# A change to a kernel

A Trainium2 kernel in raw Bass. Each change is traced through the code before it is run; then its result is given, and at the end why.

## The inputs

From the reference program:

~~~python
kernel_name = 'mk_macaron_d4_jaxref_r8_22bfd1'
~~~

The reference program's inputs, by name, type and shape:

~~~text
L0_attn_x: float32 [4, 1024, 128]
L0_attn_qkv_w: float32 [128, 384]
L0_attn_qkv_b: float32 [384]
L0_attn_out_w: float32 [128, 128]
L0_attn_out_b: float32 [128]
L0_attn_g_attn: float32 [128]
L0_attn_b_attn: float32 [128]
L0_attn_g1: float32 [128]
L0_attn_b1: float32 [128]
L0_attn_g2: float32 [128]
L0_attn_b2: float32 [128]
L0_attn_w_ctx: float32 [128, 128]
L0_attn_w_x: float32 [128, 128]
L0_attn_b_inl: float32 [128]
L0_attn_ff_w1: float32 [128, 512]
L0_attn_ff_b1: float32 [512]
L0_attn_ff_w2: float32 [512, 128]
L0_attn_ff_b2: float32 [128]
L0_ffn_w_gate: float32 [352, 128]
L0_ffn_w_up: float32 [352, 128]
L0_ffn_w_down: float32 [128, 352]
L1_attn_W_qkv: float32 [128, 384]
L1_attn_b_qkv: float32 [384]
L1_attn_W_out: float32 [128, 128]
L1_attn_b_out: float32 [128]
L1_ffn_gate_w: float32 [8, 128]
L1_ffn_gate_up_proj: float32 [8, 1024, 128]
L1_ffn_down_proj: float32 [8, 128, 512]
L2_attn_W_qkv: float32 [128, 384]
L2_attn_W_out: float32 [128, 128]
L2_ffn_shared_w1: float32 [512, 128]
L2_ffn_shared_w2: float32 [128, 512]
L2_ffn_experts_w1: float32 [8, 512, 128]
L2_ffn_experts_w2: float32 [8, 128, 512]
L2_ffn_gate_w: float32 [8, 128]
L3_attn_Wq: float32 [128, 128]
L3_attn_Wk: float32 [128, 128]
L3_attn_Wv: float32 [128, 128]
L3_attn_Wo: float32 [128, 128]
L3_ffn_w1_w: float32 [512, 128]
L3_ffn_w1_s: float32 [512]
L3_ffn_w2_w: float32 [512, 128]
L3_ffn_w2_s: float32 [512]
L3_ffn_h1_w: float32 [512, 512]
L3_ffn_h1_s: float32 [512]
L3_ffn_h2_w: float32 [512, 512]
L3_ffn_h2_s: float32 [512]
L3_ffn_w3_w: float32 [128, 512]
L3_ffn_w3_s: float32 [128]
~~~

## The kernel

This version passes the check below. Parts that the changes do not touch are left out, as marked.

~~~python
import itertools
from contextlib import ExitStack, contextmanager
import numpy as np
import concourse.bass as bass
from concourse import mybir
F32 = mybir.dt.float32
BF16 = mybir.dt.bfloat16
U32 = mybir.dt.uint32
F32R = mybir.dt.float32r
ALU = mybir.AluOpType
ACT = mybir.ActivationFunctionType
AX = mybir.AxisListType
P = 128
BATCH, SEQ = 4, 1024
TILES = BATCH * SEQ // P
CT = 4
CW = CT * P
CHUNKS = TILES // CT
HEADS, HD = 16, 8
# ... lines 20 to 22 left out
class Stage:
# ... lines 24 to 26 left out
    def sem(self, name):
        s = self.counters.enter_context(self.nc.semaphore(f"{self.name}_{name}"))
        self.sems.append(s)
        return s
    def sb(self, name, shape, dt=F32):
        return self.stack.enter_context(self.nc.sbuf_tensor(f"{self.name}_{name}", shape, dt))
# ... lines 33 to 46 left out
        for before in USED:
# ... lines 48 to 51 left out
        self.eng, self.sem, self.at = eng, sem, 0
    def start(self, value):
        self.base, self.at = value, 0
# ... lines 55 to 76 left out
class Front:
# ... lines 78 to 112 left out
    def turn(self, pe, c, u, source=None):
# ... lines 114 to 121 left out
    def ready(self, pe, c):
        pe.wait_ge(self.s_copied, c + 2)
TOPK, EXPERTS = 2, 8
# ... lines 125 to 127 left out
PAIRED = TILES * TOPK
# ... lines 129 to 131 left out
class Routes:
    def __init__(self, sb):
        widths = (P, SLOTS, SLOTS, TILES, 64, P, EXPERTS * TILES, 1)
        self.table = sb("route_table", [P, sum(widths)])
        ends = list(itertools.accumulate(widths))
        self.before, self.slot, self.trash, self.steps, self.lower, self.lane, self.inside, self.token = (
            self.table[:, e - w:e] for e, w in zip(ends, widths))
# ... lines 139 to 143 left out
def sparse_stage(nc, g, name, parts, w_all, w_down, gate_w, gated, lines, room, xrows, ys, loaded, prefetch=None):
    st = Stage(nc, name)
# ... lines 146 to 148 left out
    T, E = TILES, EXPERTS
# ... lines 150 to 152 left out
    both = lines[:, 0:4 * TOPK * CW].rearrange("p (c r k n) -> p c r k n", c=4, r=TOPK, k=CT)
    R, YB = (8, 4) if gated else (24, 4)
# ... lines 155 to 179 left out
    diff = st.sb("diff", [P, T])
    fall = st.sb("fall", [P, T])
    share = st.sb("share", [P, T])
    weight = st.sb("weight", [P, TOPK, T])
# ... lines 184 to 197 left out
    bank = [st.ps(f"bank{i}") for i in range(8)]
# ... lines 199 to 208 left out
        st.sem(n) for n in ("x_turned", "x_hi", "x_lo", "gate", "up", "silu", "h", "h_turned", "h_copied", "down", "y"))
    s_yl = [st.sem(f"y_loaded{i}") for i in range(4)]
    s_first, s_pair, s_sum = st.sem("cells_first"), st.sem("pair"), st.sem("sum")
    s_row, s_sc = g.s_row[R], g.s_scattered
# ... lines 213 to 217 left out
    UNITS = 4 * CHUNKS if shared else 0
    EARLY, CHOOSING, PLACING, ASIDE = ((2, 4, 6), 3, 3, 1) if shared else ((), 0, 0, 0)
    BEFORE = len(EARLY) + CHOOSING + PLACING + ASIDE * (GROUPS_T * TOPK - 1)
    with st.block() as block:
        @block.sync
        def _(sp):
            for part, t in zip(parts, (up_hi, up_lo)):
                for f in range(halves):
                    cols = slice(f * W, (f + 1) * W)
                    sp.dma_start(t[:, cols], part[:, cols]).then_inc(s_wl, 16)
# ... lines 228 to 236 left out
            for c in range(CHUNKS):
# ... lines 238 to 240 left out
                for rank in range(TOPK):
                    sp.dma_start(both[:, c % 4, rank], src[:, rank]).then_inc(s_yl[c % 4], 16)
        @block.gpsimd
        def _(p):
# ... lines 245 to 252 left out
            p.tensor_tensor(fall[:], g.inv_e[:, 0:1].to_broadcast([P, T]), diff[:], ALU.pow).then_inc(s_fall, 1)
            def gather(s):
                if s >= R:
                    p.wait_ge(s_xt, s - R + 1)
                p.indirect_dma_start(xr[:, s % R, :], None, xrows, bass.IndirectOffsetOnAxis(ap=rowi[:, s:s + 1], axis=0)).then_inc(s_row[s % R], 16)
# ... lines 258 to 271 left out
        def _(pe):
            def turn(c):
# ... lines 274 to 286 left out
            units = iter(range(UNITS))
# ... lines 288 to 331 left out
            def turn_x(s):
                pe.wait_ge(s_row[s % R], rows0[s % R] + 16 * (s // R + 1))
# ... lines 334 to 337 left out
            def up(s):
# ... lines 339 to 342 left out
                for half, out in ((0, A), (1, B))[:halves]:
                    mm = product(pe, out[s % 2][:], (x_hi[:, s % 2, :], x_lo[:, s % 2, :]),
                                 [t[:, half * W:(half + 1) * W][:, bass.ds(at[s], HID)] for t in (up_hi, up_lo)])
                    mm.then_inc(s_up if half == halves - 1 else s_gate, 1)
# ... lines 347 to 375 left out
        def _(a):
            units = iter(range(UNITS))
# ... lines 378 to 423 left out
        def _(v):
            link = Chain(v, s_chain)
            wide = [P, T, E]
# ... lines 427 to 443 left out
            def add(c):
                v.wait_ge(s_sdn, 4 * (c + 1))
                xt = tile_of(g.x, c * CT, CT)
                v.scalar_tensor_tensor(xt, ps_d[c][:].rearrange("p (k n) -> p k n", k=CT), 0.5, xt, ALU.mult, ALU.add).then_inc(s_sadd, 1)
# ... lines 448 to 565 left out
def ffn3_stage(nc, g, name, w, parts, loaded):
    st = Stage(nc, name)
# ... lines 568 to 590 left out
    with st.block() as block:
        @block.sync
        def _(sp):
            at = 0
            for n, s_got in zip(names, (s_wld[0], s_wld[0], s_wld[1], s_wld[2])):
                width = halves[n][0].shape[1]
                for k in range(2):
                    sp.dma_start(halves[n][k][:], parts[k][:, at:at + width]).then_inc(s_got, 16)
# ... lines 599 to 608 left out
        def _(pe):
# ... lines 610 to 613 left out
            def pair(c, u, j):
# ... lines 615 to 621 left out
                product(pe, pairs[1][:], [half[:, cut] for half in halves["f3_w2"]], x).then_inc(s_up, 1)
# ... lines 623 to 756 left out
def linear_stage(nc, g, name, w, tables, q_scale, floor, loaded):
    st = Stage(nc, name)
    f = Front(st, g)
    rope = tables is not None
    wide = [P, CT, HEADS, HD]
    HALF = HD // 2
    last = CHUNKS - 1
# ... lines 764 to 769 left out
        st.ps(n) for n in ("ps_q", "ps_qs", "ps_k", "ps_v", "ps_kv", "ps_end", "ps_den"))
# ... lines 771 to 773 left out
        st.sem(n) for n in ("ones", "q_parts", "q_turned", "k_parts", "k_turned", "qf", "kf", "cut", "den", "o", "x"))
    def heads(ap):
        return ap.rearrange("p (t h d) -> p t h d", t=CT, d=HD)
    with st.block() as block:
        @block.vector
        def _(v):
# ... lines 780 to 785 left out
            def turn_k(c, u):
# ... lines 787 to 789 left out
                v.tensor_tensor(heads(k1[:, u, :]), k, cos, ALU.mult).then_inc(s_kp, 1)
# ... lines 791 to 817 left out
            def add(c):
                v.wait_ge(s_out, c + 1)
                xt = tile_of(g.x, c * CT, CT)
                v.tensor_tensor(xt, ps_end[:].rearrange("p (t n) -> p t n", n=P), xt, ALU.add).then_inc(s_x, 1)
# ... lines 822 to 967 left out
    def largest(self, v, src, r, rows=P, nb=None):
# ... lines 969 to 971 left out
    def scaled(self, v, r, rows=P, nb=None):
# ... lines 973 to 975 left out
    def inverted(self, v, rows=P, nb=None):
        nb = nb or self.nb
        self.mv.mark("inverse", v.reciprocal(self.inverse[0:rows, 0:nb], self.scale[0:rows, 0:nb]))
    def scales(self, v, src, r, rows=P, nb=None):
# ... lines 980 to 982 left out
    def divide(self, p, src, r, rows=P, nb=None):
# ... lines 984 to 988 left out
    def round(self, v, r, rows=P, nb=None):
# ... lines 990 to 998 left out
    def back(self, p, dst, r, rows=P, nb=None):
# ... lines 1000 to 1011 left out
def start_stage(nc, g, d, w_up, w_down, s_first, s_x):
    st = Stage(nc, "fp4w")
# ... lines 1014 to 1017 left out
    bank = [st.ps(f"bank{i}") for i in range(3)]
    s_raw, s_down, s_clear, s_vec, s_q, s_turned, s_copied, s_ident, s_set = (
        st.sem(n) for n in ("raw", "raw_down", "clear", "vec", "q", "turned", "copied", "ident", "set"))
    tails = FFN0 - 2 * P
    turns = [(w_up, f * FFN0 + at, rows, (2 * f + k) * P if k < 2 else (4 + f) * P)
             for f in range(2) for k, (at, rows) in enumerate(FFN0_CUTS)]
    with st.block() as block:
        @block.sync
        def _(sp):
# ... lines 1027 to 1036 left out
            sp.dma_start(g.mask_f[:], d["mask"][:, 1]).then_inc(s_first, 16)
            sp.dma_start(g.behind[:, CW - P:CW], d["mask"][:, 0]).then_inc(s_first, 16)
# ... lines 1039 to 1041 left out
        def _(v):
# ... lines 1043 to 1050 left out
            def blocks(lo, hi):
# ... lines 1052 to 1054 left out
                def wide(t):
                    return t[:, bl].unsqueeze(2).to_broadcast([P, (hi - lo) // BLOCK, BLOCK])
                a, b = v_[:, cols], magic[:, cols]
                link.then(v.tensor_reduce(amax[:, bl], cut(raw), AX.X, ALU.max, apply_absolute_value=True))
                link.then(v.tensor_scalar(scale[:, bl], amax[:, bl], 1.0 / 6.0, 1e-12, ALU.mult, ALU.max))
                link.then(v.reciprocal(inverse[:, bl], scale[:, bl]))
                link.then(v.tensor_tensor(cut(v_), cut(raw), wide(inverse), ALU.mult))
# ... lines 1062 to 1065 left out
                v.tensor_tensor(cut(q), cut(v_), wide(scale), ALU.mult).then_inc(s_q, 1)
# ... lines 1067 to 1077 left out
            v.tensor_copy(g.mask[:], g.mask_f[:]).then_inc(s_set, 1)
        @block.tensor
        def _(pe):
            pe.wait_ge(s_ident, 16)
            pe.wait_ge(s_q, 1)
            for i, (_, _, rows, at) in enumerate(turns):
                if i >= 3:
                    pe.wait_ge(s_copied, i - 2)
                pe.transpose(bank[i % 3][:, 0:rows], q[0:rows, at:at + P], g.ident[0:rows, 0:rows]).then_inc(s_turned, 1)
            pe.wait_ge(s_q, 2)
            for k, (at, rows) in enumerate(FFN0_CUTS):
                pe.wait_ge(s_copied, 4 + k)
                pe.transpose(bank[k % 3][0:rows, 0:P], q[:, WIDE + at:WIDE + at + rows], g.ident[:]).then_inc(s_turned, 1)
        @block.scalar
        def _(a):
            for i, (dst, to, rows, _) in enumerate(turns):
                a.wait_ge(s_turned, i + 1)
                a.copy(dst[:, to:to + rows], bank[i % 3][:, 0:rows]).then_inc(s_copied, 1)
            for k, (at, rows) in enumerate(FFN0_CUTS):
                a.wait_ge(s_turned, 7 + k)
                a.copy(w_down[0:rows, k, :], bank[k % 3][0:rows, 0:P]).then_inc(s_copied, 1)
def ffn0_stage(nc, g, name, w_up, w_down, prefetch=None):
    st = Stage(nc, name, prefetch)
# ... lines 1101 to 1113 left out
        st.sem(n) for n in ("up", "silu", "h", "h_turned", "h_copied", "down_tile", "down", "summed", "zeroed"))
    last = CHUNKS - 1
    def blocks(ap):
        return ap.rearrange("p t (b k) -> p (t b) k", k=BLOCK)
    with st.block() as block:
# ... lines 1119 to 1163 left out
            def add(c):
                v.wait_ge(s_down, c + 1)
                xt = tile_of(g.x, c * CT, CT)
                v.scalar_tensor_tensor(xt, ps_d[:].rearrange("p (t n) -> p t n", n=P), 0.5, xt, ALU.mult, ALU.add).then_inc(s_sum, 1)
# ... lines 1168 to 1239 left out
        def _(pe):
            pe.sem_inc(f.s_turned, 2)
            pe.sem_inc(s_ht, 2)
            def turn(c):
                if c <= last:
                    fx.wait_done(pe, c)
                    f.turn(pe, c, c % 2, xq)
            def up(c, t):
                if c > last:
                    return
                f.ready(pe, c)
# ... lines 1251 to 1254 left out
            def down(c, t):
# ... lines 1256 to 1258 left out
                for k, (_, rows) in enumerate(FFN0_CUTS):
# ... lines 1260 to 1272 left out
            turn(0)
            up(0, 0)
            up(0, 1)
            turn(1)
# ... lines 1277 to 1280 left out
            turn(2)
            for c in range(CHUNKS):
# ... lines 1283 to 1287 left out
                turn(c + 3)
# ... lines 1289 to 1319 left out
class Steps:
# ... lines 1321 to 1326 left out
    def done(self, name, ins):
# ... lines 1328 to 1330 left out
    def wait(self, eng, b, name):
        eng.wait_ge(self.sem, (b + 1) * self.per + self.names.index(name) + 1)
    def wait_before(self, eng, b, name):
        eng.wait_ge(self.sem, b * self.per + self.names.index(name) + 1)
class Norm:
# ... lines 1336 to 1343 left out
    def statistics(self, v, tiles, r, u):
        for k, t in enumerate(tiles):
# ... lines 1346 to 1357 left out
    def apply(self, v, tiles, dst, r, u):
        v.wait_ge(self.s_rstd, r + 1)
        for k, t in enumerate(tiles):
            last = v.tensor_scalar(dst[k], t, self.mv[:, u, k, 0:1], self.rstd[:, u, k:k + 1], ALU.subtract, ALU.mult)
        return last
def qkv_stage(nc, g, name, w, affine, q_parts, k_parts, values, loaded):
    st = Stage(nc, name)
# ... lines 1365 to 1369 left out
    bank = [st.ps(n) for n in ("ps_q", "ps_k")]
    ps_v = st.ps("ps_v")
    last = CHUNKS - 1
    s_up, s_first, s_rest, s_second, s_third = ([st.sem(f"{n}_{x}") for x in "qk"] for n in ("up", "first", "rest", "second", "third"))
    s_vup, s_vout, s_ones, s_once = (st.sem(n) for n in ("v_up", "v_out", "ones", "once"))
    s_stored = [st.sem(f"stored{u}") for u in range(2)]
    with st.block() as block:
        @block.sync
        def _(sp):
            for c in range(CHUNKS):
                for side, dst in enumerate((q_parts, k_parts)):
# ... lines 1381 to 1402 left out
        def _(v):
# ... lines 1404 to 1439 left out
            for c in range(CHUNKS):
# ... lines 1441 to 1445 left out
                for side, b in enumerate(("bq", "bk")):
                    v.wait_ge(s_first[side], c + 1)
                    v.scalar_tensor_tensor(rest[:, u, side, :], bank[side][:], w[b], parts[:, u, side, 0, :],
# ... lines 1449 to 1460 left out
        def _(pe):
            pe.sem_inc(f.s_turned, 2)
            f.turn(pe, 0, 0, xn2)
            f.turn(pe, 1, 1, xn2)
            for sem, n in loaded:
                pe.wait_ge(sem, n)
            for c in range(CHUNKS):
                u = c % 2
                f.ready(pe, c)
                for side, n in enumerate("qk"):
                    if c:
                        pe.wait_ge(s_rest[side], c)
                    pe.matmul(bank[side][:], w[n], f.xT[:, u, :], start=True, stop=True).then_inc(s_up[side], 1)
# ... lines 1474 to 1479 left out
                if c + 2 <= last:
                    f.turn(pe, c + 2, u, xn2)
        @block.scalar
        def _(a):
# ... lines 1484 to 1489 left out
            for c in range(CHUNKS):
# ... lines 1491 to 1493 left out
                for side, b in enumerate(("bq", "bk")):
                    a.wait_ge(s_up[side], c + 1)
                    a.activation(parts[:, u, side, 0, :], bank[side][:], ACT.Identity, bias=w[b]).then_inc(s_first[side], 1)
# ... lines 1497 to 1505 left out
GH = 4
GROUPS = HEADS // GH
TPB = SEQ // P
CUT = 512
def core_stage(nc, g, name, causal, q_parts, k_parts, m_dram, k_sb, values, att, weights=()):
    st = Stage(nc, name)
    HALF = P // 2
    PAIRED = GH // 2
    N = BATCH * GROUPS
    q_sb = st.sb("q_sb", [P, GROUPS, PAIRED, SEQ], BF16)
    k_neg = st.sb("k_neg", [P, 2, PAIRED, CW], BF16)
    junk = st.sb("junk", [P, 3, CW], BF16)
    over = st.sb("over", [P, 2, 2, CW])
# ... lines 1519 to 1525 stand in the diff
    rec = st.sb("rec", [P, 2, CT, GH])
    w_raw, w_hi, w_lo = (st.sb(f"w_{n}", [P, 2, CUT]) if weights else None for n in ("raw", "hi", "lo"))
    s_wraw, s_wput = g.s_wraw, g.s_wput
    s_whi, s_wlo = st.sem("w_hi"), st.sem("w_lo")
    one = [st.ps(f"one{i}") for i in range(3)]
    two = [st.ps(f"two{i}", (P, 2, CW)) for i in range(2)]
    ps_o = st.ps("ps_o")
    units = list(itertools.product(range(PAIRED), range(TPB)))
    steps = []
    for c in range(2):
        for j in range((c + 1) * CT if causal else TPB):
            steps.append((c, j, max(0, j * P - c * CW) if causal else 0, causal and j >= c * CT))
# ... lines 1538 to 1548 stand in the diff
        qt = units[u][1]
        if folded(n, u):
# ... lines 1551 to 1631 stand in the diff
    nth, count, ring, wide = {}, {}, [], []
# ... lines 1633 to 1639 stand in the diff
    bank = {e: i % len(one) for i, e in enumerate(ring)}
    earlier = {e: ring[i - len(one)] if i >= len(one) else None for i, e in enumerate(ring)}
    spot = {e: i for i, e in enumerate(wide)}
    last_first = {}
    for e in events:
        if e[0] == "first":
            last_first[e[1], e[2]] = last_first[e[1]] = nth[e] + 1
    place = {e: i for i, e in enumerate(events)}
    diffs = [e for e in wide if e[0] == "diff"]
    first_diff = {n: min(spot[e] for e in diffs if e[1] == n) for n in range(N)}
    last_diff = {n: max(spot[e] for e in diffs if e[1] == n) for n in range(N)}
    assert all(place["first", *b[1:3], 1] < place[a] for a, b in zip(diffs[2:], diffs))
    def fetched(n):
        return 16 * (LOADS + (LOADS + 2) * (n // GROUPS))
    (s_first, s_read, s_row, s_rowT, s_left, s_neg, s_mst, s_mld, s_filled, s_wide, s_weighed, s_moved, s_turned, s_normed, s_rec, s_vals,
     s_zero, s_ones, s_low, s_knegs) = (
        st.sem(n) for n in ("first", "first_read", "row", "row_turned", "left", "neg", "m_stored", "m_loaded", "filled", "wide", "weighed", "moved",
                            "turned", "normed", "recip", "vals", "zero", "ones", "low", "k_neg"))
# ... lines 1658 to 1660 left out
    def fetch_rows(eng, side, n):
        b, hq = divmod(n, GROUPS)
        dst, src = ((q_sb, q_parts), (k_sb, k_parts))[side]
        for r, pair in enumerate(PAIRS):
            rows = src[pair[side], hq * GH * HD:(hq + 1) * GH * HD, b * SEQ:(b + 1) * SEQ].rearrange("(h y d) t -> y d h t", y=2, d=HD)
# ... lines 1666 to 1668 left out
    with st.block() as block:
        @block.sync
        def _(sp):
            def load(n):
                hq = n % GROUPS
                if n >= GROUPS:
                    sp.wait_ge(s_filled, spot["second", n - GROUPS, N2 - 1, 1] + 1)
# ... lines 1676 to 1685 left out
            def maxima(n):
# ... lines 1687 to 1696 left out
            maxima(0)
            for n in range(N):
                if n + 3 < N:
                    load(n + 3)
                if n + 1 < N:
                    maxima(n + 1)
        @block.gpsimd
        def _(p):
# ... lines 1705 to 1714 left out
            def copy(n):
                b, hq = divmod(n, GROUPS)
                if n >= 2:
                    p.wait_ge(s_weighed, (n - 1) * N2)
                p.tensor_copy(vals[:, hq % 2, :, :, 0:HD + 1],
                              values[:, b * TPB:(b + 1) * TPB, hq * GH:(hq + 1) * GH, :]).then_inc(s_vals, 1)
# ... lines 1721 to 1723 left out
            def cut(n):
                _, first, second, w = weights[n]
# ... lines 1726 to 1733 left out
                p.dma_start(first, hi).then_inc(s_wput[n % 2], 16)
                p.dma_start(second, lo).then_inc(s_wput[n % 2], 16)
# ... lines 1736 to 1740 left out
            share = -(-len(weights) // N)
            for n in range(N):
                copy(n)
                if n + 1 < N:
                    turn_sign(n + 1)
                for w in range(n * share, min((n + 1) * share, len(weights))):
                    cut(w)
            for n in range(min(2, len(weights))):
                p.wait_ge(s_wput[n], 32 * len(range(n, len(weights), 2)))
        @block.tensor
        def _(pe):
            def wait_bank(e):
                old = earlier[e]
                if old is None:
# ... lines 1755 to 1765 stand in the diff
                    pair, qt = units[k]
                    side, width, kc = tiles(n, k)[i]
                    rows, _ = lane(side)
                    if k == i == 0:
                        pe.wait_ge(s_loaded[hq], fetched(n))
# ... lines 1771 to 1776 stand in the diff
                    if spot[e] == first_diff[n]:
# ... lines 1778 to 1799 stand in the diff
                    if k == 0 and i == 0:
                        pe.wait_ge(s_mld, (n + 1) * 32)
                    if spot[e] >= 2:
                        pe.wait_ge(s_wide, spot[e] - 1)
# ... lines 1804 to 1814 stand in the diff
                    if k == 0:
                        pe.wait_ge(s_vals, n + 1)
                    if j == 0 and 2 * n + c >= 1:
                        pe.wait_ge(s_moved, 2 * n + c)
                    for h in range(GH):
# ... lines 1820 to 1831 stand in the diff
                a.wait_ge(s_ones, n + 1)
                fetch_rows(a, 1, n)
            for e in events:
                what, n, k, i = e
                if what == "second":
                    off, step = steps[k][2], n * N2 + k
                    a.wait_ge(s_filled, spot[e] + 1)
                    if step >= 2:
                        a.wait_ge(s_weighed, step - 1)
                    a.activation(pr[:, k % 2, i, :, off:CW], two[spot[e] % 2][:, :, off:CW], ACT.Exp, scale=HD ** -0.5).then_inc(s_wide, 1)
                elif what == "diff":
                    w = half(units[k][1])
# ... lines 1844 to 1847 left out
                elif what == "move":
                    a.wait_ge(s_weighed, n * N2 + ends[k] + 1)
# ... lines 1850 to 1852 left out
        @block.vector
        def _(v):
            for hq in range(GROUPS):
                v.memset(k_sb[:, hq].bitcast(F32), TWO_ONES).then_inc(s_ones, 1)
            v.memset(mx[:], -3.0e38).then_inc(s_low, 1)
            v.wait_ge(s_low, 1)
            for e in events:
                what, n, k, i = e
                b, hq = divmod(n, GROUPS)
# ... lines 1862 to 1868 stand in the diff
                        if i == 0:
                            v.wait_ge(s_wide, spot["diff", n, k, 0] + 1)
                        v.tensor_tensor_reduce(junk[:, bank[e], 0:width], scores, over[:, nth["diff", n, k, 0] % 2, side, 0:width], 1.0, -3.0e38,
                                               ALU.add, ALU.max, at).then_inc(s_read, 1)
                    elif causal and (kc + 1) * CW >= (qt + 1) * P:
                        v.tensor_tensor_reduce(junk[:, bank[e], 0:width], scores, g.behind[:, CW - width:CW], 1.0, -3.0e38,
                                               ALU.add, ALU.max, at).then_inc(s_read, 1)
                    else:
# ... lines 1877 to 1888 stand in the diff
                    v.wait_ge(s_left, n + 1)
# ... lines 1890 to 1898 stand in the diff
                                    .rearrange("p t (h d) -> p t h d", d=HD), heads[:, :, :, 0:HD],
                                    rec[:, k].unsqueeze(3).to_broadcast([P, CT, GH, HD]), ALU.mult).then_inc(s_normed, 1)
def project_stage(nc, g, name, att, w_out, b_out, prefetch=None):
    st = Stage(nc, name, prefetch)
    taken = st.sb("taken", [P, 2, CT, P])
    aT = st.sb("aT", [P, 2, CW])
    y = st.sb("y", [P, 2, CT, P])
    ps_t = [st.ps(f"ps_t{i}") for i in range(2)]
    ps_o = [st.ps(f"ps_o{i}") for i in range(2)]
    s_taken, s_turned, s_copied, s_up, s_y, s_summed = (st.sem(n) for n in ("taken", "turned", "copied", "up", "y", "summed"))
    with st.block() as block:
# ... lines 1910 to 1916 left out
        def _(pe):
            pe.sem_inc(s_turned, 2)
            def turn(c, u):
# ... lines 1920 to 1924 left out
            turn(0, 0)
            def body(c, u, last):
                if not last:
                    turn(c + 1, 1 - u)
# ... lines 1929 to 1955 left out
def finish0_stage(nc, g, name, att, w):
    ITERS, DT, FT = 8, 0.1, 4
    st = Stage(nc, name)
    n0, n1, n2 = (Norm(st, g, n) for n in ("norm0", "norm1", "norm2"))
    S, D, E, F = ([st.ps(f"{n}{a}") for a in range(2)] for n in "SDEF")
    z = st.sb("z", [P, 3, 2, CT, P])
    zn, zh = st.sb("zn", [P, 2, CT, P]), st.sb("zh", [P, 2, CT, P])
    aT, cT, first, qT, uT, hT = (st.sb(n, [P, 2, CW]) for n in ("aT", "cT", "t_first", "qT", "uT", "hT"))
# ... lines 1964 to 1969 left out
    (s_set, s_marked, s_ta, s_c, s_cx, s_op, s_tz, s_u, s_ts, s_th, s_f1, s_f2) = (
        st.sem(n) for n in ("set", "marked", "turn_att", "c_up", "ctx_up", "out_up", "turn_z", "u_up", "turn_s", "turn_h", "f1", "f2"))
    (s_at, s_ct, s_cc, s_so, s_t0, s_tanh, s_seed, s_ht, s_sf, s_gelu) = (
        st.sem(n) for n in ("aT", "cT", "ctx", "out_seed", "t_first", "tanh", "seed", "hT", "ff_seed", "gelu"))
    (s_z, s_z2, s_zn, s_t, s_q, s_z3, s_hn, s_y, s_x) = (
        st.sem(n) for n in ("z", "z2", "zn", "t", "q", "z3", "hn", "y", "x"))
    def tiles(t):
        return [t[:, k, :] for k in range(CT)]
# ... lines 1978 to 1987 left out
    def state(i, a):
        return tT[:, a, i % 2, :] if i else first[:, a, :]
# ... lines 1990 to 1992 left out
    with st.block() as block:
# ... lines 1994 to 2006 left out
        def _(pe):
# ... lines 2008 to 2070 left out
            for bank in S + E:
                mm = pe.matmul(bank[:], w["x"], w["ff1"], start=True, stop=True)
            mm.then_inc(s_marked, 1)
            pe.wait_ge(s_set, 3)
            for b in rounds:
                tail, ahead = has(b - 1), has(b + 1)
                for i in range(ITERS):
# ... lines 2078 to 2080 left out
                    if i == 0:
                        if tail:
                            turn_s(b - 1)
                        if ahead:
                            turn_att(b + 1)
                    if i == 1 and ahead:
                        context(b + 1)
                    if i == 2 and ahead:
# ... lines 2089 to 2091 left out
                    if i == 4:
                        if ahead:
# ... lines 2094 to 2100 left out
                    if i == 7:
                        if ahead:
# ... lines 2103 to 2106 left out
        def _(s):
# ... lines 2108 to 2122 left out
            def start(n):
                for a in two:
                    s.wait_ge(s_tz, at(n, a))
                    s.activation(first[:, a, :], F[a][:], ACT.Identity, bias=b1[:], scale=g1[:]).then_inc(s_t0, 1)
# ... lines 2127 to 2151 left out
            for b in rounds:
                tail, ahead = has(b - 1), has(b + 1)
                for i in range(ITERS):
# ... lines 2155 to 2159 left out
                    if i == 0 and ahead:
                        copy_att(b + 1)
                    if i == 1 and ahead:
                        copy_c(b + 1)
                    if i == 2 and ahead:
# ... lines 2165 to 2171 left out
                    if i == 7 and ahead:
# ... lines 2173 to 2176 left out
        def _(v):
# ... lines 2178 to 2185 left out
            def normal(n):
                for a in two:
                    n0.apply(v, rows(n, a), tiles(z[:, n % 3, a]), at(n, a) - 1, a).then_inc(s_z, 1)
            def attended(n):
                for a in two:
# ... lines 2191 to 2195 left out
                    n1.statistics(v, tiles(zz), at(n, a) - 1, a)
            def start(n):
                for a in two:
                    n1.apply(v, tiles(z[:, n % 3, a]), tiles(zn[:, a]), at(n, a) - 1, a).then_inc(s_zn, 1)
            def move(b, i, a):
# ... lines 2201 to 2205 left out
                before, scale = (qT[:, a, :], 1.0 - DT) if i else (first[:, a, :], 1.0 - DT * DT)
                v.scalar_tensor_tensor(state(i + 1, a), before, scale, uT[:, a, :], ALU.mult, ALU.add).then_inc(s_t, 1)
            def reach(b, i, a):
                v.wait_ge(s_t, scanned(b, i, a))
                ahead = (1.0 + (1.0 - DT) - DT * DT) / (1.0 - DT)
                v.scalar_tensor_tensor(qT[:, a, :], state(i + 1, a), ahead, state(i, a), ALU.mult, ALU.subtract).then_inc(s_q, 1)
            def moved(p, a):
# ... lines 2213 to 2216 left out
                n2.statistics(v, tiles(zz), at(p, a) - 1, a)
            def hidden(p):
                for a in two:
                    n2.apply(v, tiles(z[:, p % 3, a]), tiles(zh[:, a]), at(p, a) - 1, a).then_inc(s_hn, 1)
# ... lines 2221 to 2227 left out
            for b in rounds:
                tail, ahead = has(b - 1), has(b + 1)
                for i in range(ITERS):
                    if has(b):
                        for a in two:
                            move(b, i, a)
                            if i < ITERS - 1:
                                reach(b, i, a)
                    if i == 0:
                        if ahead:
# ... lines 2238 to 2240 left out
                    if i == 1 and tail:
                        moved(b - 1, 0)
                    if i == 2 and tail:
                        moved(b - 1, 1)
                    if i == 3 and tail:
                        hidden(b - 1)
                    if i == 3 and ahead:
                        normal(b + 1)
                    if i == 5 and ahead:
                        attended(b + 1)
                    if i == 6 and ahead:
# ... lines 2252 to 2256 left out
def build(nc, d, out):
    g = Globals()
    with ExitStack() as stack:
        def sb(name, shape, dt=F32):
            return stack.enter_context(nc.sbuf_tensor(name, shape, dt))
# ... lines 2262 to 2271 left out
        g.mask = sb("mask", [P, P], BF16)
        g.mask_k = g.mask[:]
# ... lines 2274 to 2288 left out
        g.s_row = {n: [sem(f"row{n}_{i}") for i in range(n)] for n in (8, 24)}
        g.s_scattered = [sem(f"scattered{i}") for i in range(4)]
        g.s_wraw, g.s_wput = ([sem(f"w_{n}{i}") for i in range(2)] for n in ("raw", "put"))
# ... lines 2292 to 2303 left out
        at = 6400
        pairs3 = []
        for n in ("f3_w3", "f3_scale", "a3_qkv", "a3_out"):
            w = d[n].shape[1]
            o3[n] = g.ar1[:, at:at + w]
            pairs3.append((o3[n], d[n]))
# ... lines 2310 to 2312 left out
        pairs3.append((o3["f3_s3"], d["f3_s3"].to_broadcast([P, P])))
        def parts(n, width):
            return [nc.dram_tensor(f"{n}_{half}", (P, width), F32).ap() for half in ("hi", "lo")]
        f3 = [(n, d[n].shape[1]) for n in ("f3_w1", "f3_w2", "f3_h1", "f3_h2")]
        F3 = sum(w for _, w in f3)
        m1_parts, m2_parts, f3_parts = parts("m1", d["m1_up"].shape[1]), parts("m2", d["m2_up"].shape[1]), parts("f3", F3)
        weights = []
        for names, to in ((["m1_up"], m1_parts), (["m2_up"], m2_parts), ([n for n, _ in f3], f3_parts)):
            done = 0
            for n in names:
                for c in range(0, d[n].shape[1], CUT):
                    w = min(CUT, d[n].shape[1] - c)
                    weights.append((d[n][:, c:c + w], *(half[:, done + c:done + c + w] for half in to), w))
                done += d[n].shape[1]
# ... lines 2327 to 2330 left out
        w_a2 = {n: a2[:, k * P:(k + 1) * P] for k, n in enumerate(("q", "qs", "k", "ks", "v", "out"))}
        tables = {"cosT": rope_T[:, 0:SEQ], "sinT": rope_T[:, SEQ:2 * SEQ], "cos": rope_t[:, 0], "sin": rope_t[:, 1]}
        w_a3 = {n: o3["a3_qkv"][:, k * P:(k + 1) * P] for k, n in enumerate("qkv")} | {"out": o3["a3_out"]}
# ... lines 2334 to 2348 left out
        cut0 = {n: a0[:, k * P:(k + 1) * P] for k, n in enumerate(("q", "k", "v", "out", "ctx", "x"))}
        col = {n: col0[:, k:k + 1] for k, n in enumerate(("bq", "bk", "b_out_col", "g_attn", "b_attn", "g1", "b1", "g2", "b2", "b_inl"))}
        w_a0 = cut0 | col | {"bv": row0[:, 0], "b_out": row0[:, 1], "ff_b2": row0[:, 2], "ff1": a0[:, 6 * P:10 * P],
                             "ff2": a0[:, 10 * P:14 * P].rearrange("p (k n) -> p k n", k=4), "ff_b1": col0[:, 10:14]}
        w_a1 = {n: a1[:, k * P:(k + 1) * P] for k, n in enumerate(("q", "k", "v", "out"))}
        w_a1 |= {"bq": col1[:, 0:1], "bk": col1[:, 1:2], "bv": row1[:, 0], "b_out": row1[:, 1]}
        k_sb = g.ar1[:, 0:4096].bitcast(BF16).rearrange("p (g h t) -> p g h t", g=GROUPS, h=GH // 2)
        values = g.ar1[:, 8192:12800].rearrange("p (t h m) -> p t h m", t=TILES, h=HEADS)
        q_parts, k_parts = (nc.dram_tensor(n, (3, P, TILES * P), BF16).ap() for n in ("q_parts", "k_parts"))
        m_dram = nc.dram_tensor("maxima", (BATCH * GROUPS, 3, GH * SEQ), BF16).ap()
# ... lines 2359 to 2361 left out
        def later(layer, pairs):
            return lambda sp: loads(sp, layer, pairs)
        start_stage(nc, g, d, w0_up, w0_down, s_first, s_x)
        ffn0_stage(nc, g, "ffn0_first", w0_up, w0_down, later("a0", pairs0))
# ... lines 2366 to 2368 left out
        ffn0_stage(nc, g, "ffn0_second", w0_up, w0_down, later("l1", pairs1))
# ... lines 2370 to 2372 left out
        project_stage(nc, g, "project1", att, w_a1["out"], w_a1["b_out"], later("l1", pairs1))
# ... lines 2374 to 2381 left out
        st = Stage(nc, "end")
# ... lines 2383 to 2453 left out
~~~

## The check

Each version is built for the chip and then run in the instruction-level simulator with its race detector on. The run must end, and the outputs must be finite and agree with the reference within bounds. A version can fail by a data race, a semaphore race, a deadlock, NaN or inf, wrong values, a read of memory that it has not written, or a refusal by the build. The simulator fills memory that was never written with NaN and refuses most reads of bytes that still belong to an earlier tile.

## Change 1, to the kernel above

~~~diff
--- before.py
+++ after.py
@@ -1519,7 +1519,7 @@
     pr = st.sb("pr", [P, 2, 2, 2, CW])
     vals = st.sb("vals", [P, 2, TPB, GH, 32])
     oT = st.sb("oT", [P, 2, CW])
-    mx = st.sb("mx", [P, GH * TPB, 2])
+    mx = st.sb("mx", [P, 2, GH * TPB, 2])
     mrow = st.sb("mrow", [P, GH * TPB])
     left = st.sb("left", [GH * TPB, P])
     nm = st.sb("nm", [GH * TPB, 3, P], BF16)
@@ -1538,11 +1538,12 @@
     N2 = len(steps)
     ends = [max(k for k, s in enumerate(steps) if s[0] == c) for c in range(2)]
     HEAD = HEAD_UNITS[causal]
+    NOTE, PIPE, REACH, WEIGH_LEAD = 60, 170, 12, -300
     def folded(n, u):
         pair, qt = units[u]
         if n == 0 or n == 1 and u < HEAD:
             return 2 <= u and (qt > 0 or not causal)
-        return qt >= TPB - 2 if causal else u % 4 == 3
+        return qt == TPB - 1 if causal else u % 4 == 3
     def half(qt):
         return (qt + 1) * P // 2 if causal else CW
     def tiles(n, u):
@@ -1551,81 +1552,127 @@
             return [(side, half(qt), 0) for side in range(2)]
         keys = (qt + 1) * P if causal else SEQ
         return [(side, min(CW, keys - kc * CW), kc) for kc in range(-(-keys // CW)) for side in range(2)]
-    def cost(n, u, width):
-        return width + 84
     def order():
-        items = []
+        firsts = {n: [("first", n, u, i) for u in range(len(units)) for i in range(len(tiles(n, u)))] for n in range(N)}
+        todo = []
         for n in range(N):
-            for u in range(len(units)):
-                items += [("first", n, u, i, cost(n, u, w)) for i, (_, w, _) in enumerate(tiles(n, u))]
-            items += [("rows", n, 0, 0, 250), ("gap", n, 0, 0, 350), ("maxima", n, 0, 0, 900)]
-        cuts = []
-        for n in range(N):
-            m = min(n + 1, N - 1)
-            if n + 1 < N:
-                cuts.append(max(i for i, e in enumerate(items) if e[1] == m and (e[2] < HEAD and e[0] == "first")) + 1)
-        cuts.append(len(items))
-        heads = [max(i for i, e in enumerate(items) if e[1] == n and e[0] == "maxima") + 1 for n in range(N)]
-        stops = [max(cuts[n], heads[n]) for n in range(N)]
-        events, done = [], set()
-        def fold(e, ahead):
-            n, u = e[1], e[2]
-            if e[0] == "first" and folded(n, u) and (n, u) not in done:
-                done.add((n, u))
-                events.append(("diff", n, u, 0))
-        def put(e):
-            if e[0] != "gap":
-                fold(e, 0)
-                events.append(e[:4])
-        fill = items[:stops[0]]
-        for i, e in enumerate(fill):
-            for later in fill[i:i + 3]:
-                fold(later, 0)
-            put(e)
-        weight = [2 * (CW - off) + 120 for _, _, off, _ in steps]
-        slots = []
-        for n in range(N):
-            mine = items[stops[n]:stops[n + 1]] if n + 1 < N else []
-            total, full = sum(weight), sum(e[4] for e in mine)
-            spent, reach = 0, 0.0
-            for k in range(N2):
-                for part in range(4):
-                    reach += weight[k] / 4 / total * full
-                    now = []
-                    while mine and (spent + mine[0][4] / 2 <= reach or k == N2 - 1 and part == 3):
-                        spent += mine[0][4]
-                        now.append(mine.pop(0))
-                    slots.append(now)
-        moved = None
-        for j in range(N * N2 + 1):
-            n, k = divmod(j, N2)
-            mine = slots[4 * j:4 * j + 4] or [[]] * 4
-            if n < N:
-                events.append(("second", n, k, 0))
-                for e in mine[0]:
-                    put(e)
-                events.append(("second", n, k, 1))
-            for e in mine[1]:
-                put(e)
-            if j:
-                b, i = divmod(j - 1, N2)
-                events.append(("weigh", b, i, 0))
-                if i in ends:
-                    events.append(("move", b, ends.index(i), 0))
-            for e in mine[2]:
-                put(e)
-            if moved is not None:
-                events.append(("out", *moved, 0))
-                moved = None
-            if j and i in ends:
-                moved = (b, ends.index(i))
-            for e in mine[3]:
-                put(e)
-            for later in slots[4 * j + 8:4 * j + 12]:
-                for e in later:
-                    fold(e, 2)
-        if moved is not None:
-            events.append(("out", *moved, 0))
+            late = firsts[n + 1][:4] if n + 1 < N else []
+            early = firsts[n][4:] if n else firsts[n]
+            todo += [*early, ("rows", n, 0, 0), *late[:2], ("turn", n, 0, 0), *late[2:], ("split", n, 0, 0)]
+        plain = [e for e in todo if e[0] == "first" and folded(e[1], e[2]) and e[3] == 0]
+        events, at, free = [], {"pe": 0, "act": 0, "dve": 0}, {}
+        ring, wide, done = [], [], {}
+        first = second = weigh = diff = 0
+        moves, norms = [], []
+        span = [CW - off for _, _, off, _ in steps]
+        def ring_free():
+            return done[ring[-3]] if len(ring) >= 3 else 0
+        def wide_free():
+            return done[wide[-2]] if len(wide) >= 2 else 0
+        def act(ready, cost):
+            at["act"] = max(at["act"], ready) + cost
+            return at["act"]
+        def dve(ready, cost):
+            at["dve"] = max(at["dve"], ready) + cost
+            return at["dve"]
+        def issue(ready, cost):
+            at["pe"] = max(at["pe"], ready) + cost
+            return at["pe"] + PIPE
+        while weigh < N * N2 or first < len(todo) or moves or norms:
+            options = []
+            while first < len(todo) and todo[first][0] in ("rows", "split"):
+                e = todo[first]
+                n = e[1]
+                events.append(e)
+                if e[0] == "rows":
+                    done[e] = dve(0, 250)
+                else:
+                    done["turn", n, 0, 0] = dve(done["turned", n], 1250) - 500 + NOTE
+                    done["known", n] = at["dve"] + 5000
+                first += 1
+            if first < len(todo):
+                e = todo[first]
+                n, u = e[1:3]
+                if e[0] == "turn":
+                    options.append((max(ring_free(), done["rows", n, 0, 0] + NOTE), at["dve"], "turn", e))
+                elif n <= second // (2 * N2) + 2:
+                    if not folded(n, u) or ("diff", n, u, 0) in done:
+                        options.append((ring_free(), at["dve"], "first", e))
+            if diff < len(plain) and plain[diff][1] <= second // (2 * N2) + 2 and todo.index(plain[diff]) - first < REACH:
+                e = plain[diff]
+                near = todo.index(e) - first
+                if diff < 2 or ("read", plain[diff - 2][1], plain[diff - 2][2]) in done:
+                    options.append((wide_free(), at["act"] - (3000 if near < 3 else 0), "diff", ("diff", e[1], e[2], 0)))
+            if second < 2 * N * N2:
+                n, k, i = second // (2 * N2), second // 2 % N2, second % 2
+                if ("known", n) in done and second // 2 - weigh < 2:
+                    options.append((max(wide_free(), done["known", n]), at["act"], "second", ("second", n, k, i)))
+            if weigh < N * N2 and ("second", *divmod(weigh, N2), 1) in done:
+                n, k = divmod(weigh, N2)
+                ready = done["second", n, k, 1]
+                if steps[k][1] == 0 and len(done_moves := [m for m in done if m[0] == "move"]):
+                    ready = max(ready, max(done[m] for m in done_moves))
+                options.append((ready, at["act"] - WEIGH_LEAD, "weigh", ("weigh", n, k, 0)))
+            pending = [t for t in todo[first:first + 3] if t[0] == "split"]
+            for m in moves[:0 if pending else 1]:
+                options.append((max(ring_free(), done["move", *m, 0] + NOTE), at["dve"] + 600, "out", ("out", *m, 0)))
+            now = max(at["pe"], min(o[0] for o in options))
+            ready, _, what, e = min((o for o in options if o[0] <= now), key=lambda o: o[1])
+            _, n, k, i = e
+            events.append(e)
+            if what == "first":
+                width = tiles(n, k)[i][1]
+                ring.append(e)
+                seen = issue(ready, width * 5 // 24 + 30) + NOTE
+                if folded(n, k):
+                    seen = max(seen, done["diff", n, k, 0])
+                done[e] = dve(seen, width * 25 // 24 + 80) + NOTE
+                if i == len(tiles(n, k)) - 1:
+                    done["read", n, k] = done[e]
+                first += 1
+                if norms and norms[0][1] <= len(ring):
+                    m = norms.pop(0)[0]
+                    events.append(("norm", *m, 0))
+                    done["out", *m, 0] = dve(done["outed", m], 600) + NOTE
+            elif what == "diff":
+                w = half(units[k][1])
+                wide.append(e)
+                seen = issue(ready, w * 5 // 6 + (107 if causal else 0) + 60) + NOTE
+                if diff >= 2:
+                    seen = max(seen, done["read", plain[diff - 2][1], plain[diff - 2][2]])
+                done[e] = act(seen, w * 5 // 3 + 100) + NOTE
+                diff += 1
+            elif what == "second":
+                w = span[k]
+                wide.append(e)
+                seen = issue(ready, w * 5 // 12 + (107 if steps[k][3] else 0) + 40) + NOTE
+                if second >= 4:
+                    seen = max(seen, done["weighed", second // 2 - 2])
+                done[e] = act(seen, w * 5 // 3 + 80) + NOTE
+                second += 1
+            elif what == "weigh":
+                done["weighed", weigh] = issue(ready, span[k] * 5 // 3 + 140) + NOTE
+                weigh += 1
+                if k in ends:
+                    m = (n, ends.index(k))
+                    events.append(("move", *m, 0))
+                    done["move", *m, 0] = act(done["weighed", weigh - 1], 550) + NOTE
+                    moves.append(m)
+            elif what == "turn":
+                ring.append(e)
+                done["turned", n] = issue(ready, 300) + NOTE
+                done[e] = done["turned", n] + 3000
+                first += 1
+            elif what == "out":
+                m = moves.pop(0)
+                ring.append(e)
+                done["outed", m] = issue(ready, 600) + NOTE
+                done[e] = done["outed", m] + 1500
+                norms.append((m, len(ring) + 1))
+            if norms and not any(o[2] == "first" for o in options):
+                m = norms.pop(0)[0]
+                events.append(("norm", *m, 0))
+                done["out", *m, 0] = dve(done["outed", m], 600) + NOTE
         return events
     events = order()
     LOADS = 2 * 2 * len(PAIRS)
@@ -1633,7 +1680,7 @@
     for e in events:
         nth[e] = count.get(e[0], 0)
         count[e[0]] = nth[e] + 1
-        if e[0] in ("first", "maxima", "out"):
+        if e[0] in ("first", "turn", "out"):
             ring.append(e)
         elif e[0] in ("second", "diff"):
             wide.append(e)
@@ -1755,11 +1802,18 @@
                     return
                 if old[0] == "first":
                     pe.wait_ge(s_read, nth[old] + 1)
-                elif old[0] == "maxima":
+                elif old[0] == "turn":
                     pe.wait_ge(s_left, old[1] + 1)
                 else:
                     pe.wait_ge(s_normed, nth[old] + 1)
-            for e in events:
+            def turns(side, later):
+                if side is not None:
+                    return 1 - side, side
+                begin = tiles(*later[1:3])[later[3]][0] if later and later[0] == "first" else 0
+                return begin, 1 - begin
+            work = [e for e in events if e[0] in ("first", "diff", "turn", "second", "weigh", "out")]
+            last = None
+            for e, later in itertools.zip_longest(work, work[1:]):
                 what, n, k, i = e
                 hq = n % GROUPS
                 if what == "first":
@@ -1771,6 +1825,7 @@
                     wait_bank(e)
                     pe.matmul(one[bank[e]][:, 0:width], q_sb[rows, hq, pair, qt * P:(qt + 1) * P],
                               k_sb[rows, hq, pair, kc * CW:kc * CW + width], start=True, stop=True).then_inc(s_first, 1)
+                    last = side
                 elif what == "diff":
                     pair, qt = units[k]
                     w, into = half(qt), two[spot[e] % 2]
@@ -1778,22 +1833,25 @@
                         pe.wait_ge(s_knegs, n + 1)
                     if spot[e] >= 2:
                         pe.wait_ge(s_wide, spot[e] - 1)
-                    for side in range(2):
-                        if causal:
+                    if causal:
+                        for side in range(2):
                             pe.matmul(into[:, side, w - P:w], g.mask_k, g.identb[:], start=True, stop=False, skip_group_check=True)
-                    for side in range(2):
+                    both = turns(None if causal else last, later)
+                    for side in both:
                         rows, _ = lane(side)
                         pe.matmul(into[:, side, 0:w], q_sb[rows, hq, pair, qt * P:(qt + 1) * P], k_sb[rows, hq, pair, w:2 * w],
                                   start=not causal, stop=False, skip_group_check=True)
-                    for side in range(2):
+                    for side in both:
                         rows, _ = lane(side)
                         mm = pe.matmul(into[:, side, 0:w], q_sb[rows, hq, pair, qt * P:(qt + 1) * P], k_neg[rows, n % 2, pair, 0:w],
                                        start=False, stop=True, skip_group_check=True)
                     mm.then_inc(s_filled, 1)
-                elif what == "maxima":
+                    last = both[1]
+                elif what == "turn":
                     wait_bank(e)
                     pe.wait_ge(s_row, n + 1)
                     pe.matmul(one[bank[e]][0:GH * TPB, 0:P], mrow[:], g.ident[:], start=True, stop=True).then_inc(s_rowT, 1)
+                    last = None
                 elif what == "second":
                     c, j, off, mask = steps[k]
                     into = two[spot[e] % 2]
@@ -1804,11 +1862,13 @@
                     if mask:
                         for side in range(2):
                             pe.matmul(into[:, side, off:off + P], g.identb[:], g.mask_k, start=True, stop=False, skip_group_check=True)
-                    for side in range(2):
+                    both = turns(None if mask else last, later)
+                    for side in both:
                         rows, pair = lane(i * 2 + side)
                         mm = pe.matmul(into[:, side, off:CW], k_sb[rows, hq, pair, j * P:(j + 1) * P],
                                        q_sb[rows, hq, pair, c * CW + off:(c + 1) * CW], start=not mask, stop=True, skip_group_check=mask)
                     mm.then_inc(s_filled, 1)
+                    last = both[1]
                 elif what == "weigh":
                     c, j, off, _ = steps[k]
                     pe.wait_ge(s_wide, spot["second", n, k, 1] + 1)
@@ -1820,12 +1880,14 @@
                         mm = pe.matmul(ps_o[h * 32:(h + 1) * 32, off:CW], vals[:, hq % 2, j, h, :], pr[:, k % 2, h // 2, h % 2, off:CW],
                                        start=(j == 0), stop=(k in ends), skip_group_check=True)
                     mm.then_inc(s_weighed, 1)
+                    last = None
                 elif what == "out":
                     wait_bank(e)
                     pe.wait_ge(s_moved, 2 * n + k + 1)
                     for t in range(CT):
                         mm = pe.transpose(one[bank[e]][:, t * P:(t + 1) * P], oT[:, k, t * P:(t + 1) * P], g.ident[:])
                     mm.then_inc(s_turned, 1)
+                    last = None
         @block.scalar
         def _(a):
             for n in range(2):
@@ -1862,7 +1924,7 @@
                 if what == "first":
                     pair, qt = units[k]
                     side, width, kc = tiles(n, k)[i]
-                    at = mx[:, (2 * pair + side) * TPB + qt, kc:kc + 1]
+                    at = mx[:, n % 2, (2 * pair + side) * TPB + qt, kc:kc + 1]
                     scores = one[bank[e]][:, 0:width]
                     v.wait_ge(s_first, nth[e] + 1)
                     if folded(n, k):
@@ -1877,12 +1939,12 @@
                         v.tensor_reduce(at, scores, AX.X, ALU.max).then_inc(s_read, 1)
                 elif what == "rows":
                     v.wait_ge(s_read, last_first[n])
-                    v.tensor_reduce(mrow[:], mx[:], AX.X, ALU.max).then_inc(s_row, 1)
-                elif what == "maxima":
+                    v.tensor_reduce(mrow[:], mx[:, n % 2], AX.X, ALU.max).then_inc(s_row, 1)
+                elif what == "split":
                     v.wait_ge(s_rowT, n + 1)
                     if n:
                         v.wait_ge(s_mst, n * 16)
-                    turned = one[bank[e]][0:GH * TPB, 0:P]
+                    turned = one[bank["turn", n, 0, 0]][0:GH * TPB, 0:P]
                     v.tensor_scalar(nm[:, 0, :], turned, -1.0, None, ALU.mult).then_inc(s_neg, 1)
                     v.wait_ge(s_neg, n * 3 + 1)
                     v.scalar_tensor_tensor(left[:], turned, -1.0, nm[:, 0, :], ALU.mult, ALU.subtract).then_inc(s_left, 1)
@@ -1890,9 +1952,9 @@
                     v.tensor_copy(nm[:, 1, :], left[:]).then_inc(s_neg, 1)
                     v.wait_ge(s_neg, n * 3 + 2)
                     v.tensor_tensor(nm[:, 2, :], left[:], nm[:, 1, :], ALU.subtract).then_inc(s_neg, 1)
-                elif what == "out":
+                elif what == "norm":
                     v.wait_ge(s_turned, nth[e] + 1)
-                    heads = one[bank[e]][:].rearrange("p (t h m) -> p t h m", t=CT, m=32)
+                    heads = one[bank["out", n, k, 0]][:].rearrange("p (t h m) -> p t h m", t=CT, m=32)
                     v.reciprocal(rec[:, k], heads[:, :, :, HD]).then_inc(s_rec, 1)
                     v.wait_ge(s_rec, nth[e] + 1)
                     v.tensor_tensor(att[:, b * TPB + k * CT:b * TPB + (k + 1) * CT, hq * GH * HD:(hq + 1) * GH * HD]
~~~

### Trace

1. Hunks in order.
   - `mx` grows to `[P, 2, 32, 2]`, which adds 256 bytes per partition.
   - Constants are added, and the causal fold narrows to `qt == TPB - 1`.
   - `order()` becomes a greedy scheduler. "maxima" splits into "turn" (PE) and "split" (DVE). "out" splits into "out" (PE) and "norm" (DVE).
   - The ring of three `one` banks now holds first, turn and out.
   - `wait_bank` is renamed to match. PE walks `work` with `last`/`later` to pick the side order in diff and second.
   - DVE indexes `mx` by `n % 2` and takes banks through the "turn" and "out" keys.

2. Who writes `mx` before the first read? `v.memset(mx[:], -3.0e38)` covers the whole new tensor, and `v.wait_ge(s_low, 1)` follows it. "rows" n reads `mx[:, n % 2]` after `s_read >= last_first[n]`. `todo` holds every first of n before rows n, so that count covers them. Slot n%2 is next written by firsts of n+2. Those come after split n on DVE, and split n waits for `s_rowT`, which stands behind `s_row`. The buffer is ordered.

3. `mrow` and `left` are single. Rows n+1 overwrites `mrow`, while turn n reads it. Split n precedes `early` of n+1 and waits `s_rowT, n + 1`, so the PE read has ended. Within a split, `left` keeps its waits on `s_left` and `s_neg`, and the `s_mst` wait still protects `nm`.

4. Ring around a turn. For n=0 the tail is rows 0, F1.0, F1.1, turn 0, F1.2, F1.3, split 0. With turn 0 at ring index t, F1.2 is t+1, F1.3 is t+2, and the next entry t+3 waits `s_left >= 1`, with split already before it on DVE. Could an out fall between and push F1.3 to t+3? After the turn, `todo[first:first+3]` is F1.2, F1.3, split, so `pending` removes out. For n=N-1 the tail is turn, split, and nothing can intervene. No cycle arises here.

5. Ring around an out at index r. The entry r+3 waits `s_normed, nth[old] + 1`. With `(m, len(ring) + 1)` the stored value is r+2. The first at r+1 makes len r+2, so the norm follows it. If the next entry is a turn, no option is named "first" and the final branch emits the norm at once. Norms leave in FIFO order, so `nth` of norm equals `nth` of out. The bank is `bank["out", n, k, 0]`, the one written. `s_turned` and `s_rec` counts agree.

6. Can `min` meet an empty list? At the end, weighs are done and a last out is taken with no "first" among the options. Its norm is appended in the same pass. With turn pending, turn itself is an option. The list stays non-empty until the loop ends.

7. Wide ring. The second for step s needs `second // 2 - weigh < 2`, so weighs 0..s-2 are in the list. ACT waits `s_weighed, step - 1`, which those meet. For s=2 that is weigh 0, and for the last step it is weigh N*N2-3. PE's `s_wide, spot[e] - 1` refers to an evacuation already listed. A diff from the third on needs `("read", ...)` of diff-2 in `done`. That key is set only at the unit's last tile, so the kept assertion holds.

8. Loads and signs with the longer lead. A first of n needs `n <= second // (2 * N2) + 2`. `load(n)` waits for the last second of n-4, and n-2 has begun by then. Split n+2 needs the store of maxima n+1, which SP issues after `load(n + 3)`, behind the seconds of n-1. Late firsts of n+3 precede turn n+2 and need batch n+1 open, so no loop closes. For the last batch no such load exists. The gpsimd `turn_sign(n)` follows `copy(n - 1)`, which needs the weighs of n-3. A diff of n lies at least 12 entries past the first tile of n (u=3 or u=7, n≥2), so with `REACH` it cannot be taken at the instant the bound opens.

9. Does out ever starve? An out has ready time at least `ring_free()` and key `at["dve"] + 600`. A first has ready time `ring_free()` and key `at["dve"]`. A first in the options therefore always wins. Outs run only when the next item is a turn not yet ready, a folded unit without its diff, or a first held by the n bound, or when `todo` has no item left. The next move of the same k rewrites `oT[:, k]`, so out (n-1,k) must precede weighing after move (n,k). The generator has no explicit term for this.

10. Size of that risk. Full-attention costs per batch for n≥2 are:
    - DVE: 56 tiles at about 613, plus 2700, giving about 37000.
    - ACT: 32 at 933, plus 4 at 953, plus 1100, giving about 34800.
    - PE: about 35100.

    These are near balance. ACT has only two wide slots while a 993-unit weigh can stand in front of a refill, so its effective time is longer and firsts may run to the bound, where outs flow. If the lead stays near one batch, the turn gap offers about one out per batch against two moves. The printed costs do not settle which happens. `HEAD_UNITS` and the move's wait (lines 1850 to 1852) are left out.

11. PE side order. `turns` returns a permutation of 0 and 1. Each side of `two` is 512 fp32, one 2 KiB bank, so row halves write different banks, as the Trainium skill's PSUM page requires of different row tiles. For a diff, both starts precede both accumulations on each bank. In the causal case the masks open the groups in both banks first. `mm` is the last issued matmul, and the skill's TensorE page states that matmuls complete in program order, so one increment on `s_filled` covers both.

12. Operands. DVE reads PSUM `turned` and `heads` as one PSUM tensor input each. `mx[:, n % 2]` is `[P, 32, 2]` reduced on X into `[P, 32]`, and `at` remains `[P, 1]`. All are legal.

13. Weighing. The bank waits, counts, `mx` slots and matmul groups close. The riskiest new access is the ring entry three after a turn, closed by `pending` together with `pe.wait_ge(s_left, old[1] + 1)`. The remaining doubt is a late out behind moves, which would show as a deadlock. The forecast leans to a pass, with deadlock as the alternative.

Verdict before the run: it passes the check (chance of passing: 62 in 100).

### Result

The version deadlocked.

~~~text
DeadlockException: Deadlock detected!
simulate(): machine quiescent with 13 timeline(s) still parked — deadlock:
  Core 0: ACT waits for PE, PE waits for ACT.
  The program has branches, so an instruction said to be still to come may never run.
  Core 0: ACT is stuck at I-7958 (TensorCopy, kernel.py:1914): core0_turned (Sem219) is 0 and must be >= 1. PE I-3767 (Matmult, kernel.py:1888) would add 1, but comes 27 instructions after I-3729, where PE is stuck; 31 more instructions would add to it.
  Core 0: PE is stuck at I-3729 (Matmult, kernel.py:1868): core0_wide (Sem216) is 54 and must be >= 55. ACT I-7961 (Activation, kernel.py:1903) would add 1, but comes 2 instructions after I-7958, where ACT is stuck; 376 more instructions would add to it.
  Core 0: PL is stuck at I-2812 (TensorCopy, kernel.py:1766): core0_weighed (Sem217) is 16 and must be >= 24. PE I-3736 
~~~

## Trying a fix

Step 9 found it. With core0_weighed at 16, ACT's move I-7958 needs core0_turned 1; that out, I-3767, lies 27 instructions behind PE's I-3729, which needs core0_wide 55 from ACT's I-7961, after the move. The generator must list that out first.

~~~diff
--- before.py
+++ after.py
@@ -1599,5 +1599,5 @@
                     if not folded(n, u) or ("diff", n, u, 0) in done:
                         options.append((ring_free(), at["dve"], "first", e))
-            if diff < len(plain) and plain[diff][1] <= second // (2 * N2) + 2 and todo.index(plain[diff]) - first < REACH:
+            if diff < len(plain) and plain[diff][1] <= weigh // N2 + 2 and todo.index(plain[diff]) - first < REACH:
                 e = plain[diff]
                 near = todo.index(e) - first
@@ -1608,5 +1608,5 @@
                 if ("known", n) in done and second // 2 - weigh < 2:
                     options.append((max(wide_free(), done["known", n]), at["act"], "second", ("second", n, k, i)))
-            if weigh < N * N2 and ("second", *divmod(weigh, N2), 1) in done:
+            if weigh < N * N2 and ("second", *divmod(weigh, N2), 1) in done and (len(moves) < 2 or weigh % N2 not in ends):
                 n, k = divmod(weigh, N2)
                 ready = done["second", n, k, 1]
@@ -1616,5 +1616,5 @@
             pending = [t for t in todo[first:first + 3] if t[0] == "split"]
             for m in moves[:0 if pending else 1]:
-                options.append((max(ring_free(), done["move", *m, 0] + NOTE), at["dve"] + 600, "out", ("out", *m, 0)))
+                options.append((max(ring_free(), done["move", *m, 0] + NOTE), at["dve"] + (600 if len(moves) < 2 else -600), "out", ("out", *m, 0)))
             now = max(at["pe"], min(o[0] for o in options))
             ready, _, what, e = min((o for o in options if o[0] <= now), key=lambda o: o[1])
~~~

A third move now cannot be listed with two outs owed, and an owed out then outranks firsts, so each move follows the out it waits for. Holding a weigh could let a diff overtake the weighs that `copy` needs before the next `turn_sign`; bounding diffs by `weigh // N2 + 2` closes that. Outs beside ready firsts still get their norm by the next first. Left-out waits remain the doubt; a pass is likelier. Chance of passing: 77 in 100.

The patched version passed the check.

The run confirms that the patch removes the cycle; it was not run on a chip. It cures the fault and gives up two freedoms: a half-ending weigh cannot run with two outs owed, and diffs open later, at `weigh // N2 + 2`. No run tested the three changed lines apart; that the limit on `moves` breaks the cycle follows from the code. In the forecast, "an owed out then outranks firsts" holds only for an out that is ready and that `pending` does not withhold. That every move waits like the reported one rests on left-out lines.

## Why change 1 failed

Two in-order streams that wait crosswise deadlock when their waits and their orders close a cycle; placing every wait's supplier ahead of it in the one list that both follow rules that out. The code gives this rule, and the Trainium skill's page on hangs names an unsatisfiable set of semaphore waits as a cause, so a chip would hang too (not run). Before the change, `order()` appended each out one step after its move, long before the next move of that half.

The trace in hindsight. Step 9 reached the place: out (n-1,k) "must precede weighing after move (n,k). The generator has no explicit term for this." More exactly, it must precede any PE work that waits for move (n,k) or for ACT work listed behind it. Step 7 found the evacuation behind `s_wide` already listed, which is true but not enough, because a move that waits for a later out can stand before it on ACT.

Step 10 then left the matter open with "Full-attention costs" only: 56 tiles and 32 seconds. The same `order()` serves the causal case, which was never weighed. There `N2` is 12, and a batch with n≥2 has 44 first tiles, not 56. The failing stage is causal: the 24 that gpsimd's `copy` waits for is a multiple of 12 and not of 16.

Step 10 also hoped that firsts would meet their bound, but `n <= second // (2 * N2) + 2` admits firsts two batches ahead, so they can hold outs back across a whole batch. Reading PE's `oT[:, k]` beside `moves`, a list with no limit on its length, showed a missing condition rather than a matter of timing. The patched version supplies it with `len(moves) < 2`.

Step 13 nevertheless ranked the ring entry after a turn as riskiest and leaned to a pass. The patched version passes with that ring and the `mx` slots untouched.

To carry over. When a fixed emission order becomes a cost-driven one, check for each wait that its supplier is forced into the list ahead of it, or at least ahead of whatever on the supplier's engine depends on work behind that wait, for every configuration the generator serves; estimated times do not replace that condition.
